# A change to a kernel

A Trainium2 kernel in raw Bass. Each change is traced through the code before it is run; then its result is given, and at the end why.

## The inputs

The reference program's inputs, by name, type and shape:

~~~text
x: float32 [16, 128, 128]
ctx_1024: float32 [16, 128, 128]
L0_xattn_Wq: float32 [128, 128]
L0_xattn_bq: float32 [128]
L0_xattn_Wk: float32 [128, 128]
L0_xattn_bk: float32 [128]
L0_xattn_Wv: float32 [128, 128]
L0_xattn_bv: float32 [128]
L0_xattn_Wo: float32 [128, 128]
L0_xattn_bo: float32 [128]
L0_ffn_Wr: float32 [128, 16]
L0_ffn_Wg: float32 [16, 128, 64]
L0_ffn_Wu: float32 [16, 128, 64]
L0_ffn_Wd: float32 [16, 64, 128]
L0_ffn_Sg: float32 [128, 128]
L0_ffn_Su: float32 [128, 128]
L0_ffn_Sd: float32 [128, 128]
~~~

## The kernel

This version passes the check below. Parts that the changes do not touch are left out, as marked.

~~~python
from contextlib import ExitStack
import numpy as np
import concourse.bass as bass
from concourse import mybir
F32 = mybir.dt.float32
F32R = mybir.dt.float32r
F16 = mybir.dt.float16
BF16 = mybir.dt.bfloat16
ALU = mybir.AluOpType
ACT = mybir.ActivationFunctionType
AX_X = mybir.AxisListType.X
P = 128
H, DH = 16, 8
HG = 4
NHG = H // HG
NB = 2
T = NB * P
E, FE = 16, 64
NCH = E * FE // P + 1
SHARED = NCH - 1
PAIRS = SHARED // 2
EPS = 1e-5
BIAS_A = 1000.0
BIAS_SCALE = 16384.0
SPLIT_SLOPES = 7
SMALL_SLOPES = 4
SROWS = 4 * DH
ZROWS = 96
AROWS = ZROWS + 2
def at_start(i):
    return isinstance(i, int) and i == 0
def slopes():
    hh = np.arange(1, H + 1, dtype=np.float32)
    return np.exp(-np.power(np.float32(5000.0), (hh - 1) / (H - 1) * np.float32(0.8))).astype(np.float32)
def constants():
    i = np.arange(P)
    dist = ((BIAS_A + np.abs(i[:, None] - i[None, :])) / BIAS_SCALE).astype(np.float16)
    return {"c_ident": np.eye(P, dtype=np.float32), "c_dist": dist}
def xattn_moe_kernel(nc, x, ctxT, wqkvoT, bqk, bv, bo, wgT, wuT, wd, wr, c_ident, c_dist, out):
    NG = x.shape[1] // NB
# ... lines 41 to 45 left out
    with stack:
        def sb(name, shape, dt=F32):
            return stack.enter_context(nc.sbuf_tensor(name, shape, dt))
        def psum(name, shape):
            return stack.enter_context(nc.psum_tensor(name, shape, F32))
        def sem(name):
            return stack.enter_context(nc.semaphore(name))
# ... lines 53 to 61 left out
        wr_hi, wr_lo = sb("wr_hi", [P, E], F32R), sb("wr_lo", [P, E], F32R)
        ident, ident16 = sb("ident", [P, P]), sb("ident16", [P, P], F16)
        dist16 = sb("dist16", [P, P], F16)
        slope_hi = sb("slope_hi", [P, SPLIT_SLOPES, P], F16)
        slope_lo = sb("slope_lo", [P, SPLIT_SLOPES, P], F16)
        slope_small = sb("slope_small", [P, SMALL_SLOPES, P], BF16)
        neg_half, eps_sb = sb("neg_half", [P, NB]), sb("eps_sb", [P, NB])
# ... lines 69 to 72 left out
        xn, xnT = sb("xn", [P, NB, P]), sb("xnT", [P, T])
        qk_parts = sb("qk_parts", [P, 4, 2, T], F16)
        stacks_sb = sb("stacks_sb", [AROWS, H, 2, T], F16)
        qs, ks = stacks_sb[:, :, 0], stacks_sb[:, :, 1]
        v_aug = sb("v_aug", [P, NB, 2, 4, 32])
        nmax = sb("nmax", [P, NB, H])
        nsplit = sb("nsplit", [P, NB, 2, H], F16)
        nmT = sb("nmT", [2 * H, NB, P], F16)
        probs = sb("probs", [P, NB, H * P])
        pv_sb = sb("pv_sb", [P, 4 * P])
        rden = sb("rden", [P, 4, 4])
        attn, attnT = sb("attn", [P, P]), sb("attnT", [P, P])
        xb = sb("xb", [P, NB, P])
        stats2, mv2 = sb("stats2", [P, NB, 6]), sb("mv2", [P, NB, 2])
        ve2, rstd2 = sb("ve2", [P, NB]), sb("rstd2", [P, NB])
        x2n = sb("x2n", [P, NB, P])
        x2_hi, x2_lo = sb("x2_hi", [P, T], F32R), sb("x2_lo", [P, T], F32R)
        lmax, lsh, le = sb("lmax", [P, NB]), sb("lsh", [P, NB, E]), sb("le", [P, NB, E])
        lsum, lrec = sb("lsum", [P, NB]), sb("lrec", [P, NB])
        pr = sb("pr", [P, NB, E + 8])
        top8, drop8 = sb("top8", [P, NB, 8]), sb("drop8", [P, NB, 8])
        rest = sb("rest", [P, NB, E + 8])
        cw = sb("cw", [P, NB, E])
        cwT = sb("cwT", [E, T])
        crep = sb("crep", [P, NCH - 1, T])
        th, tg = sb("th", [P, 2, T]), sb("tg", [P, 2, T])
        hid = sb("hid", [P, NCH, T])
        carrier, pool_carrier = sb("carrier", [P, 1]), sb("pool_carrier", [P, 2])
        cw_dram = nc.dram_tensor("cw_dram", [NG, E, T], F32, kind="Internal").ap()
        ps_s = [psum("ps_s0", [P, 512]), psum("ps_s1", [P, 512])]
        ps_st = [psum("ps_st0", [P, 512]), psum("ps_st1", [P, 512])]
        ps_pv = psum("ps_pv", [P, 512])
        ps_up = [psum("ps_up0", [P, 2, T]), psum("ps_up1", [P, 2, T])]
        ps_dn = psum("ps_dn", [P, T])
        ps_nm = ps_s[0][0:2 * H, 0:P // 2].bitcast(F16)
        ps_qk, ps_v = ps_st[1], ps_s[1][:, 0:T]
        ps_x2T, ps_lg, ps_cwT = ps_st[0][:, 0:T], ps_st[0][:, T:T + NB * E], ps_pv[0:E, 0:T]
        ps_xT = ps_s[0][:, T:2 * T]
        ps_aT, ps_o = ps_pv[:, 0:P], ps_pv[:, P:2 * P]
        s_x, s_wqkvo, s_small, s_const, s_wexp = (sem(n) for n in ("s_x", "s_wqkvo", "s_small", "s_const", "s_wexp"))
        s_ctx, s_stack, s_cwd, s_crep, s_out = (sem(n) for n in ("s_ctx", "s_stack", "s_cwd", "s_crep", "s_out"))
        s_nm = [sem("s_nm0"), sem("s_nm1")]
        pool_setup, dve_setup, act_setup = sem("pool_setup"), sem("dve_setup"), sem("act_setup")
        xT_mm, qk_mm, v_mm, s_mm, nm_mm, st_mm, pv_mm, pvT_mm, aT_mm, o_mm, x2T_mm, lg_mm, cwT_mm, up_mm, dn_mm = (
            sem(n) for n in ("xT_mm", "qk_mm", "v_mm", "s_mm", "nm_mm", "st_mm", "pv_mm", "pvT_mm", "aT_mm", "o_mm",
                             "x2T_mm", "lg_mm", "cwT_mm", "up_mm", "dn_mm"))
        xT_sb, qkhi_sb, nm_sb, exp_sb, pvev_sb, aT_sb, x2hi_sb, lexp_sb, cwT_sb, tanh_sb = (
            sem(n) for n in ("xT_sb", "qkhi_sb", "nm_sb", "exp_sb", "pvev_sb", "aT_sb", "x2hi_sb", "lexp_sb", "cwT_sb",
                             "tanh_sb"))
        st1_sb, mv1_sb, xn_sb, qklo_sb, v_sb, max_sb, nh_sb, ns_sb, rden_sb, attn_sb, x1_sb, st2_sb, mv2_sb, x2n_sb = (
            sem(n) for n in ("st1_sb", "mv1_sb", "xn_sb", "qklo_sb", "v_sb", "max_sb", "nh_sb", "ns_sb", "rden_sb",
                             "attn_sb", "x1_sb", "st2_sb", "mv2_sb", "x2n_sb"))
        x2lo_sb, lmax_sb, lsh_sb, route_sb, cw_sb, tg_sb, hid_sb, y_sb = (
            sem(n) for n in ("x2lo_sb", "lmax_sb", "lsh_sb", "route_sb", "cw_sb", "tg_sb", "hid_sb", "y_sb"))
        ve1_sb, rstd1_sb, xb_sb, ve2_sb, rstd2_sb, hc_sb, pairs_sb, ctx_sb = (
            sem(n) for n in ("ve1_sb", "rstd1_sb", "xb_sb", "ve2_sb", "rstd2_sb", "hc_sb", "pairs_sb", "ctx_sb"))
        own = sem("pool_own")
        stack_pads = sem("stack_pads")
        LATE_DOWN = 5
        ROUTE = 6
        def run_steps(eng, step):
            step(0, 1, 2, 3)
            with eng.Fori(1, NG - 3) as k:
                step(k, k + 1, k + 2, k + 3)
            step(NG - 3, NG - 2, NG - 1, None)
            step(NG - 2, NG - 1, None, None)
            step(NG - 1, None, None, None)
        block = stack.enter_context(nc.Block())
        @block.sync
        def _(sp):
            def stacks(p):
                if not at_start(p):
                    sp.wait_ge(st_mm, 2 * NHG * p)
                sp.wait_ge(pairs_sb, 3 * p + 3)
                if at_start(p):
                    sp.wait_ge(stack_pads, 3)
                for t in range(4):
                    sp.dma_start(stacks_sb[DH * t:DH * (t + 1)].rearrange("d h k t -> d h (k t)"),
                                 qk_parts[:, t].rearrange("p k t -> p (k t)")).then_inc(s_stack, 16)
            def shift_rows(a, b):
                sp.wait_ge(nm_sb, 2 * a + b + 1)
                sp.dma_start(qs[ZROWS:AROWS, :, b * P:(b + 1) * P], nmT[:, b, :]).then_inc(s_nm[b], 16)
            def spread_weights(f):
                if not at_start(f):
                    sp.wait_ge(hc_sb, PAIRS * f)
                sp.wait_ge(cwT_sb, f + 1)
                sp.dma_start(cw_dram[f], cwT[:]).then_inc(s_cwd, 16)
                sp.wait_ge(s_cwd, 16 * f + 16)
                for odd in range(2):
                    src = bass.AP(cw_dram.tensor, f * (E * T) + odd * T, [[0, FE], [2 * T, E // 2], [1, T]])
                    sp.dma_start(crep[FE * odd:FE * (odd + 1), :, :], src).then_inc(s_crep, 16)
            def store(f):
                sp.wait_ge(y_sb, f + 1)
                sp.dma_start(out[:, bass.ds(f * NB, NB), :], x1_all[:, bass.ds(f * NB, NB), :]).then_inc(s_out, 16)
            def step(f, a, p, q):
                if a is not None:
                    shift_rows(a, 0)
                if f is not None:
                    spread_weights(f)
                if a is not None:
                    shift_rows(a, 1)
                if f is not None and not at_start(f):
                    store(f - 1)
                if p is not None:
                    stacks(p)
            sp.dma_start(x_all[:, 0:NB, :], x[:, 0:NB, :]).then_inc(s_x, 16)
# ... lines 179 to 199 left out
        def _(pe):
            mm = nc.tensor.matmul
            def project_x(p):
                pe.wait_ge(xn_sb, p + 1)
                if at_start(p):
                    pe.wait_ge(s_const, 32)
                for b in range(NB):
                    last = nc.tensor.transpose(ps_xT[:, b * P:(b + 1) * P], xn[:, b, :], ident[:])
                last.then_inc(xT_mm, 1)
            def project_q(p):
                pe.wait_ge(xT_sb, p + 1)
                if at_start(p):
                    pe.wait_ge(dve_setup, 2)
                    pe.wait_ge(s_wqkvo, 32)
                mm(ps_qk[:, 0:T], wT[:, 0, :], xnT[:], start=True, stop=True)
            def project_k(p):
                if at_start(p):
                    pe.wait_ge(s_ctx, 16)
                elif isinstance(p, int) and p == 1:
                    pe.wait_ge(s_ctx, 32)
                mm(ps_qk[:, T:2 * T], wT[:, 1, :], ctx_all[:, bass.ds(p * T, T)], start=True, stop=True).then_inc(qk_mm, 1)
            def project_v(p):
                pe.wait_ge(ctx_sb, p + 1)
                if not at_start(p):
                    pe.wait_ge(max_sb, 2 * NHG * p)
                for b in range(NB):
                    last = mm(ps_v[:, b * P:(b + 1) * P], ctx_g[:, b * P:(b + 1) * P], wT[:, 2, :], start=True, stop=True)
                last.then_inc(v_mm, 1)
            def scores(a, b, g, p=None):
                bank, n = ps_s[g % 2], 2 * NHG * a + NHG * b + g
                if b == 0 and g == 0:
                    pe.wait_ge(s_stack, 64 * a + 64)
                    if p is not None:
                        pe.wait_ge(xT_sb, p + 1)
                    if at_start(a):
                        pe.wait_ge(own, 8)
                        pe.wait_ge(stack_pads, 3)
                elif b == 0 and g == 1:
                    pe.wait_ge(v_sb, a + 1)
                else:
                    pe.wait_ge(max_sb, n - 1)
                    if b == 1 and g == 0:
                        pe.wait_ge(nm_sb, 2 * a + 1)
                if g == 0:
                    mm(bank[:], dist16[:], slope_hi[:, 0:HG, :], start=True, stop=False, skip_group_check=True)
                for h in range(HG * g, HG * g + HG):
                    o = (h - HG * g) * P
                    last = mm(bank[:, o:o + P], qs[0:ZROWS, h, b * P:(b + 1) * P], ks[0:ZROWS, h, b * P:(b + 1) * P],
                              start=(g > 0), stop=True, skip_group_check=True)
                last.then_inc(s_mm, 1)
            def shift_T(a, b):
                pe.wait_ge(ns_sb, 2 * a + b + 1)
                nc.tensor.transpose(ps_nm, nsplit[:, b, :, :].rearrange("p s h -> p (s h)"), ident16[:]).then_inc(nm_mm, 1)
            def scores_T(a, b, g, f=None, p=None):
                bank = ps_st[g % 2]
                if f is not None:
                    pe.wait_ge(lsh_sb, f + 1)
                if p is not None:
                    pe.wait_ge(qklo_sb, 2 * p + 2)
                if at_start(a) and b == 0:
                    if g >= 2:
                        pe.wait_ge(exp_sb, g - 1)
                else:
                    pe.wait_ge(exp_sb, 2 * NHG * a + NHG * b + g - 1)
                if g == 0:
                    pe.wait_ge(s_nm[b], 16 * a + 16)
                h0, first = HG * g, True
                n_split = min(max(SPLIT_SLOPES - h0, 0), HG)
                n_small = min(max(SPLIT_SLOPES + SMALL_SLOPES - h0, 0), HG) - n_split
                if n_split:
                    for part in (slope_hi, slope_lo):
                        mm(bank[:, 0:n_split * P], dist16[:], part[:, h0:h0 + n_split, :], start=first, stop=False,
                           skip_group_check=True)
                        first = False
                if n_small:
                    j = h0 + n_split - SPLIT_SLOPES
                    mm(bank[:, n_split * P:(n_split + n_small) * P], dist16[:], slope_small[:, j:j + n_small, :],
                       start=first, stop=False, skip_group_check=True)
                    first = False
                for h in range(h0, h0 + HG):
                    o = (h - h0) * P
                    last = mm(bank[:, o:o + P], ks[:, h, b * P:(b + 1) * P], qs[:, h, b * P:(b + 1) * P],
                              start=first, stop=True, skip_group_check=True)
                    first = False
                last.then_inc(st_mm, 1)
            def weigh_values(a, b, f=None):
                pe.wait_ge(exp_sb, 2 * NHG * a + NHG * (b + 1))
                if b == 0:
                    pe.wait_ge(v_sb, a + 1)
                if f is not None:
                    pe.wait_ge(cwT_sb, f + 1)
                if not (at_start(a) and b == 0):
                    pe.wait_ge(x1_sb, 2 * a + b)
                for r in range(2):
                    n = (3, 1)[r]
                    for c in range(4):
                        h = 3 * c if r == 0 else 12 + c
                        last = mm(ps_pv[32 * c:32 * c + 32, r * 3 * P:(r * 3 + n) * P], v_aug[:, b, r, c, :],
                                  probs[:, b, h * P:(h + n) * P], start=True, stop=True, skip_group_check=True)
                last.then_inc(pv_mm, 1)
            def values_T(a, b):
                pe.wait_ge(pvev_sb, 2 * a + b + 1)
                for l in range(4):
                    last = nc.tensor.transpose(ps_pv[:, l * P:(l + 1) * P], pv_sb[:, l * P:(l + 1) * P], ident[:])
                last.then_inc(pvT_mm, 1)
            def attention_T(a, b):
                pe.wait_ge(attn_sb, 2 * a + b + 1)
                nc.tensor.transpose(ps_aT, attn[:], ident[:]).then_inc(aT_mm, 1)
            def project_out(a, b):
                pe.wait_ge(aT_sb, 2 * a + b + 1)
                mm(ps_o, attnT[:], wT[:, 3, :], start=True, stop=True).then_inc(o_mm, 1)
            def expert_in_T(f):
                pe.wait_ge(x2n_sb, NB * f + NB)
                for b in range(NB):
                    last = nc.tensor.transpose(ps_x2T[:, b * P:(b + 1) * P], x2n[:, b, :], ident[:])
                last.then_inc(x2T_mm, 1)
            def router(f):
                for b in range(NB):
                    for n, (u, w) in enumerate(((x2_lo, wr_hi), (x2_hi, wr_lo), (x2_hi, wr_hi))):
                        last = mm(ps_lg[:, b * E:(b + 1) * E], u[:, b * P:(b + 1) * P], w[:], start=(n == 0), stop=(n == 2))
                last.then_inc(lg_mm, 1)
            def weights_T(f):
                pe.wait_ge(cw_sb, f + 1)
                for b in range(NB):
                    last = nc.tensor.transpose(ps_cwT[:, b * P:(b + 1) * P], cw[:, b, :], ident[:])
                last.then_inc(cwT_mm, 1)
            def up(f, c):
                if c == 0:
                    pe.wait_ge(x2hi_sb, f + 1)
                    if at_start(f):
                        pe.wait_ge(act_setup, 3)
                        pe.wait_ge(dve_setup, 5)
                if not (at_start(f) and c < 2):
                    pe.wait_ge(hid_sb, NCH * f + max(c - 1, 0))
                gate_up = ((wg_hi, wg_lo), (wu_hi, wu_lo))
                for k, weights in enumerate(gate_up):
                    for n, w in enumerate(weights):
                        mm(ps_up[c % 2][:, k, :], w[:, c, :], x2_hi[:], start=(k == 0 and n == 0), stop=False,
                           skip_group_check=True)
                if c == 0:
                    pe.wait_ge(x2lo_sb, f + 1)
                for k, (hi, _) in enumerate(gate_up):
                    last = mm(ps_up[c % 2][:, k, :], hi[:, c, :], x2_lo[:], start=False, stop=True, skip_group_check=True)
                last.then_inc(up_mm, 1)
            def down(f, chunks):
                for c in chunks:
                    if c == 0:
                        if at_start(f):
                            pe.wait_ge(pool_setup, 1)
                        else:
                            pe.wait_ge(y_sb, f)
                    if c == SHARED:
                        pe.wait_ge(hid_sb, NCH * f + NCH)
                    elif c % 2 == 0:
                        pe.wait_ge(hc_sb, PAIRS * f + c // 2 + 1)
                    for b in range(NB):
                        last = mm(ps_dn[:, b * P:(b + 1) * P], hid[:, c, b * P:(b + 1) * P], wd_sb[:, c, :],
                                  start=(c == 0 and b == 0), stop=(c == SHARED), skip_group_check=True)
                    last.then_inc(dn_mm, 1)
            def step(f, a, p, q):
                fs, as_, ps, qs_ = f is not None, a is not None, p is not None, q is not None
                late = fs and not at_start(f)
                def late_down(*chunks):
                    if late: down(f - 1, chunks)
                if as_: scores(a, 0, 0, p)
                late_down(5)
                if as_: scores(a, 0, 1)
                if ps:
                    project_q(p)
                    project_k(p)
                if as_: scores(a, 0, 2)
                if fs: expert_in_T(f)
                if as_: scores(a, 0, 3)
                late_down(6)
                if fs:
                    up(f, 0)
                    up(f, 1)
                if as_: shift_T(a, 0)
                if fs: router(f)
                late_down(7)
                if fs:
                    up(f, 2)
                    up(f, 3)
                if as_:
                    scores_T(a, 0, 0, f=f)
                    scores(a, 1, 0)
                    scores_T(a, 0, 1, p=p)
                    scores(a, 1, 1)
                late_down(8)
                if fs: weights_T(f)
                if as_:
                    scores_T(a, 0, 2)
                    scores(a, 1, 2)
                if fs: up(f, 4)
                if as_:
                    scores_T(a, 0, 3)
                    scores(a, 1, 3)
                if as_: weigh_values(a, 0, f)
                if as_: shift_T(a, 1)
                if fs: up(f, 5)
                if as_: values_T(a, 0)
                if fs: up(f, 6)
                if ps: project_v(p)
                if as_:
                    attention_T(a, 0)
                    scores_T(a, 1, 0)
                    project_out(a, 0)
                    scores_T(a, 1, 1)
                if fs: up(f, 7)
                if as_: scores_T(a, 1, 2)
                if qs_: project_x(q)
                if as_: scores_T(a, 1, 3)
                if fs: down(f, (0, 1))
                if as_:
                    weigh_values(a, 1)
                if fs: down(f, (2,))
                if as_: values_T(a, 1)
                if fs: down(f, (3, 4))
                if as_: attention_T(a, 1)
                if fs: up(f, 8)
                if as_: project_out(a, 1)
            step(None, None, None, 0)
            step(None, None, 0, 1)
            step(None, 0, 1, 2)
            run_steps(pe, step)
            down(NG - 1, range(LATE_DOWN, NCH))
        @block.scalar
        def _(act):
            fn = nc.scalar.activation
            def x_T(p):
                act.wait_ge(xT_mm, p + 1)
                fn(xnT[:], ps_xT, ACT.Copy).then_inc(xT_sb, 1)
            def qk_high(p):
                act.wait_ge(qk_mm, p + 1)
                if at_start(p):
                    act.wait_ge(dve_setup, 2)
                else:
                    act.wait_ge(s_stack, 64 * p)
                for k in range(2):
                    fn(qk_parts[:, 0, k, :], ps_qk[:, k * T:(k + 1) * T], ACT.Identity, bias=bqk_sb[:, k:k + 1]).then_inc(qkhi_sb, 1)
            def shift_copy(a, b):
                act.wait_ge(nm_mm, 2 * a + b + 1)
                if not at_start(a):
                    act.wait_ge(s_nm[b], 16 * a)
                fn(nmT[:, b, :], ps_nm, ACT.Copy).then_inc(nm_sb, 1)
            def exponential(a, b, g):
                act.wait_ge(st_mm, 2 * NHG * a + NHG * b + g + 1)
                if g == 0 and not at_start(a):
                    act.wait_ge(pv_mm, 2 * a + b - 1)
                fn(probs[:, b, g * HG * P:(g + 1) * HG * P], ps_st[g % 2][:], ACT.Exp).then_inc(exp_sb, 1)
            def values_copy(a, b):
                act.wait_ge(pv_mm, 2 * a + b + 1)
                if not (at_start(a) and b == 0):
                    act.wait_ge(pvT_mm, 2 * a + b)
                fn(pv_sb[:], ps_pv[:], ACT.Copy).then_inc(pvev_sb, 1)
            def attention_copy(a, b):
                act.wait_ge(aT_mm, 2 * a + b + 1)
                if not (at_start(a) and b == 0):
                    act.wait_ge(o_mm, 2 * a + b)
                fn(attnT[:], ps_aT, ACT.Copy).then_inc(aT_sb, 1)
            def x2_high(f):
                act.wait_ge(x2T_mm, f + 1)
                if not at_start(f):
                    act.wait_ge(up_mm, NCH * f)
                fn(x2_hi[:], ps_x2T, ACT.Copy).then_inc(x2hi_sb, 1)
            def router_exp(f):
                act.wait_ge(lsh_sb, f + 1)
                if not at_start(f):
                    act.wait_ge(route_sb, ROUTE * f)
                fn(le[:], lsh[:], ACT.Exp).then_inc(lexp_sb, 1)
            def weights_copy(f):
                act.wait_ge(cwT_mm, f + 1)
                if not at_start(f):
                    act.wait_ge(s_cwd, 16 * f)
                fn(cwT[:], ps_cwT, ACT.Copy).then_inc(cwT_sb, 1)
            def tanh(f, c):
                act.wait_ge(up_mm, NCH * f + c + 1)
                if not (at_start(f) and c < 2):
                    act.wait_ge(tg_sb, NCH * f + max(c - 1, 0))
                fn(th[:, c % 2, :], ps_up[c % 2][:, 0, :], ACT.Tanh, scale=0.5).then_inc(tanh_sb, 1)
            def step(f, a, p, q):
                fs, as_, ps, qs_ = f is not None, a is not None, p is not None, q is not None
                if fs: x2_high(f)
                if ps: qk_high(p)
                if fs: tanh(f, 0)
                if as_: shift_copy(a, 0)
                if fs:
                    tanh(f, 1)
                    router_exp(f)
                    tanh(f, 2)
                if as_: exponential(a, 0, 0)
                if fs: tanh(f, 3)
                if as_: exponential(a, 0, 1)
                if fs: weights_copy(f)
                if as_: exponential(a, 0, 2)
                if fs: tanh(f, 4)
                if as_:
                    exponential(a, 0, 3)
                    shift_copy(a, 1)
                    values_copy(a, 0)
                if fs:
                    tanh(f, 5)
                    tanh(f, 6)
                if as_:
                    attention_copy(a, 0)
                    exponential(a, 1, 0)
                    exponential(a, 1, 1)
                if fs: tanh(f, 7)
                if as_: exponential(a, 1, 2)
                if qs_: x_T(q)
                if as_:
                    exponential(a, 1, 3)
                    values_copy(a, 1)
                    attention_copy(a, 1)
                if fs: tanh(f, 8)
            nc.scalar.preload_act_table(ACT.Exp)
            step(None, None, None, 0)
            step(None, None, 0, 1)
            act.wait_ge(s_wexp, 64)
            fn(wg_hi[:], wg_sb[:], ACT.Copy).then_inc(act_setup, 1)
            fn(wu_hi[:], wu_sb[:], ACT.Copy).then_inc(act_setup, 1)
            fn(wr_hi[:], wr_sb[:], ACT.Copy).then_inc(act_setup, 1)
            step(None, 0, 1, 2)
            run_steps(act, step)
        @block.vector
        def _(dve):
            v = nc.vector
            def carry_wait():
                v.memset(carrier[:], 0.0)
            def norm1_stats(p):
                if at_start(p):
                    dve.wait_ge(s_x, 16)
                elif isinstance(p, int) and p == 1:
                    dve.wait_ge(s_x, 32)
                for b in range(NB):
                    v.bn_stats(stats1[:, b, :], x_all[:, p * NB + b, :]).then_inc(st1_sb, 1)
            def norm1_mean(p):
                dve.wait_ge(st1_sb, NB * p + NB)
                if not at_start(p):
                    dve.wait_ge(ve1_sb, p)
                carry_wait()
                for b in range(NB):
                    v.bn_aggr(mv1[:, b, :], stats1[:, b, :]).then_inc(mv1_sb, 1)
            def norm1(p):
                dve.wait_ge(rstd1_sb, p + 1)
                dve.wait_ge(mv1_sb, NB * p + NB)
                if not at_start(p):
                    dve.wait_ge(xT_mm, p)
                for b in range(NB):
                    last = v.tensor_scalar(xn[:, b, :], x_all[:, p * NB + b, :], mv1[:, b, 0:1], rstd1[:, b:b + 1],
                                           ALU.subtract, ALU.mult)
                last.then_inc(xn_sb, 1)
            def qk_low(p, k):
                dve.wait_ge(qkhi_sb, 2 * p + 2)
                if not at_start(p):
                    dve.wait_ge(s_stack, 64 * p)
                v.scalar_tensor_tensor(out=qk_parts[:, 1, k, :], in0=ps_qk[:, k * T:(k + 1) * T], scalar=bqk_sb[:, k:k + 1],
                                       in1=qk_parts[:, 0, k, :], op0=ALU.add, op1=ALU.subtract).then_inc(qklo_sb, 1)
            def values(p):
                dve.wait_ge(v_mm, p + 1)
                if not at_start(p):
                    dve.wait_ge(pv_mm, 2 * p)
                for b in range(NB):
                    for r, (h0, n) in enumerate(((0, 3), (12, 1))):
                        w = n * DH
                        src = ps_v[:, b * P + h0 * DH:b * P + h0 * DH + 4 * w].rearrange("p (c w) -> p c w", c=4)
                        bias = bv_rep[:, h0 * DH:h0 * DH + 4 * w].rearrange("p (c w) -> p c w", c=4)
                        last = v.tensor_tensor(v_aug[:, b, r, :, 0:w], src, bias, ALU.add)
                last.then_inc(v_sb, 1)
            def row_max(a, b, g):
                dve.wait_ge(s_mm, 2 * NHG * a + NHG * b + g + 1)
                v.tensor_reduce(nmax[:, b, HG * g:HG * g + HG], ps_s[g % 2][:].rearrange("p (h j) -> p h j", h=HG), AX_X, ALU.max,
                                negate=True).then_inc(max_sb, 1)
            def max_high(a, b):
                dve.wait_ge(max_sb, 2 * NHG * a + NHG * (b + 1))
                v.tensor_copy(nsplit[:, b, 0, :], nmax[:, b, :]).then_inc(nh_sb, 1)
            def max_low(a, b):
                dve.wait_ge(nh_sb, 2 * a + b + 1)
                v.tensor_tensor(nsplit[:, b, 1, :], nmax[:, b, :], nsplit[:, b, 0, :], ALU.subtract).then_inc(ns_sb, 1)
            def row_sums(a, b):
                dve.wait_ge(pvT_mm, 2 * a + b + 1)
                row = ps_pv[:].ap[0]
                v.reciprocal(rden[:], bass.AP(ps_pv, 24, [list(row), [P, 4], [32, 4]])).then_inc(rden_sb, 1)
            def normalise(a, b):
                row = ps_pv[:].ap[0]
                dve.wait_ge(rden_sb, 2 * a + b + 1)
                if not (at_start(a) and b == 0):
                    dve.wait_ge(aT_mm, 2 * a + b)
                v.tensor_tensor(attn[:, 0:96].rearrange("p (c l d) -> p l c d", c=4, l=3),
                                bass.AP(ps_pv, 0, [list(row), [P + DH, 3], [32, 4], [1, DH]]),
                                rden[:, 0:3, :].unsqueeze(3).to_broadcast([P, 3, 4, DH]), ALU.mult)
                v.tensor_tensor(attn[:, 96:128].rearrange("p (c d) -> p c d", c=4),
                                bass.AP(ps_pv, 3 * P, [list(row), [32, 4], [1, DH]]),
                                rden[:, 3, :].unsqueeze(2).to_broadcast([P, 4, DH]), ALU.mult).then_inc(attn_sb, 1)
            def residual1(a, b):
                dve.wait_ge(o_mm, 2 * a + b + 1)
                dve.wait_ge(xb_sb, a + 1)
                v.tensor_tensor(x1_all[:, a * NB + b, :], ps_o, xb[:, b, :], ALU.add).then_inc(x1_sb, 1)
            def norm2_stats(a, b):
                dve.wait_ge(x1_sb, 2 * a + b + 1)
                carry_wait()
                v.bn_stats(stats2[:, b, :], x1_all[:, a * NB + b, :]).then_inc(st2_sb, 1)
            def norm2_mean(a, b):
                dve.wait_ge(st2_sb, 2 * a + b + 1)
                if not at_start(a):
                    dve.wait_ge(ve2_sb, 2 * a + b - 1)
                carry_wait()
                v.bn_aggr(mv2[:, b, :], stats2[:, b, :]).then_inc(mv2_sb, 1)
            def norm2(a, b):
                dve.wait_ge(rstd2_sb, 2 * a + b + 1)
                dve.wait_ge(mv2_sb, 2 * a + b + 1)
                if not at_start(a):
                    dve.wait_ge(x2T_mm, a)
                v.tensor_scalar(x2n[:, b, :], x1_all[:, a * NB + b, :], mv2[:, b, 0:1], rstd2[:, b:b + 1],
                                ALU.subtract, ALU.mult).then_inc(x2n_sb, 1)
            def x2_low(f):
                dve.wait_ge(x2hi_sb, f + 1)
                if not at_start(f):
                    dve.wait_ge(up_mm, NCH * f)
                v.tensor_tensor(x2_lo[:], ps_x2T, x2_hi[:].bitcast(F32), ALU.subtract).then_inc(x2lo_sb, 1)
            logits = ps_lg.rearrange("p (b e) -> p b e", b=NB)
            def router_max(f):
                dve.wait_ge(lg_mm, f + 1)
                v.tensor_reduce(lmax[:], logits, AX_X, ALU.max).then_inc(lmax_sb, 1)
            def router_shift(f):
                if not at_start(f):
                    dve.wait_ge(lexp_sb, f)
                dve.wait_ge(lmax_sb, f + 1)
                v.tensor_tensor(lsh[:], logits, lmax[:].unsqueeze(2).to_broadcast([P, NB, E]), ALU.subtract).then_inc(lsh_sb, 1)
            def route(f, i):
                if i == 0:
                    dve.wait_ge(lexp_sb, f + 1)
                else:
                    dve.wait_ge(route_sb, ROUTE * f + i)
                if i == 0:
                    last = v.tensor_reduce(lsum[:], le[:], AX_X, ALU.add)
                elif i == 1:
                    last = v.reciprocal(lrec[:], lsum[:])
                elif i == 2:
                    last = v.tensor_tensor(pr[:, :, 0:E], le[:], lrec[:].unsqueeze(2).to_broadcast([P, NB, E]), ALU.mult)
                elif i == 3:
                    carry_wait()
                    for b in range(NB):
                        last = v.max(top8[:, b, :], pr[:, b, 0:E])
                elif i == 4:
                    last = v.tensor_copy(drop8[:, :, 0:2], top8[:, :, 0:2])
                elif i == 5:
                    carry_wait()
                    for b in range(NB):
                        last = v.match_replace(rest[:, b, :], drop8[:, b, :], pr[:, b, :], 0.0)
                else:
                    if not at_start(f):
                        dve.wait_ge(cwT_mm, f)
                    v.tensor_tensor(cw[:], pr[:, :, 0:E], rest[:, :, 0:E], ALU.subtract).then_inc(cw_sb, 1)
                    return
                last.then_inc(route_sb, 1)
            def gate(f, c):
                dve.wait_ge(tanh_sb, NCH * f + c + 1)
                v.scalar_tensor_tensor(out=tg[:, c % 2, :], in0=th[:, c % 2, :], scalar=1.0, in1=ps_up[c % 2][:, 0, :],
                                       op0=ALU.add, op1=ALU.mult).then_inc(tg_sb, 1)
            def hidden(f, c):
                dve.wait_ge(tg_sb, NCH * f + c + 1)
                v.tensor_tensor(hid[:, c, :], tg[:, c % 2, :], ps_up[c % 2][:, 1, :], ALU.mult).then_inc(hid_sb, 1)
            def residual2(f):
                dve.wait_ge(dn_mm, NCH * f + NCH)
                x1 = x1_all[:, bass.ds(f * NB, NB), :]
                v.tensor_tensor(x1, ps_dn[:].rearrange("p (b d) -> p b d", b=NB), x1, ALU.add).then_inc(y_sb, 1)
            def step(f, a, p, q):
                fs, as_, ps, qs_ = f is not None, a is not None, p is not None, q is not None
                if as_: row_max(a, 0, 0)
                if fs: norm2(f, 1)
                if as_:
                    row_max(a, 0, 1)
                    row_max(a, 0, 2)
                if fs: x2_low(f)
                if as_:
                    row_max(a, 0, 3)
                    max_high(a, 0)
                    max_low(a, 0)
                if fs:
                    gate(f, 0)
                    hidden(f, 0)
                    gate(f, 1)
                    router_max(f)
                    hidden(f, 1)
                    router_shift(f)
                if ps: qk_low(p, 0)
                if fs: route(f, 0)
                if ps: qk_low(p, 1)
                if fs:
                    route(f, 1)
                    gate(f, 2)
                    route(f, 2)
                    hidden(f, 2)
                    route(f, 3)
                if as_: row_max(a, 1, 0)
                if fs: route(f, 4)
                if qs_: norm1_stats(q)
                if fs:
                    route(f, 5)
                    gate(f, 3)
                    route(f, 6)
                if as_: row_max(a, 1, 1)
                if fs: hidden(f, 3)
                if as_: row_max(a, 1, 2)
                if qs_: norm1_mean(q)
                if as_: row_max(a, 1, 3)
                if fs: gate(f, 4)
                if as_: max_high(a, 1)
                if fs: hidden(f, 4)
                if as_: max_low(a, 1)
                if fs:
                    if not at_start(f): residual2(f - 1)
                if qs_: norm1(q)
                if fs:
                    gate(f, 5)
                    hidden(f, 5)
                if as_:
                    row_sums(a, 0)
                    normalise(a, 0)
                if fs:
                    gate(f, 6)
                    hidden(f, 6)
                if as_: residual1(a, 0)
                if fs: gate(f, 7)
                if as_: norm2_stats(a, 0)
                if fs: hidden(f, 7)
                if as_:
                    norm2_mean(a, 0)
                    row_sums(a, 1)
                    norm2(a, 0)
                    normalise(a, 1)
                if ps: values(p)
                if as_:
                    residual1(a, 1)
                    norm2_stats(a, 1)
                if fs: gate(f, 8)
                if as_: norm2_mean(a, 1)
                if fs: hidden(f, 8)
            v.memset(stacks_sb[0:ZROWS, 0:H // 2].bitcast(F32), 0.0).then_inc(stack_pads, 1)
            v.memset(stacks_sb[0:ZROWS, H // 2:].bitcast(F32), 0.0).then_inc(stack_pads, 1)
            v.memset(ks[ZROWS:AROWS, :, :], 1.0).then_inc(stack_pads, 1)
            dve.wait_ge(s_wqkvo, 32)
            v.tensor_scalar(wT[:, 0, :], wT[:, 0, :], q_scale, None, ALU.mult).then_inc(dve_setup, 1)
            v.tensor_scalar(bqk_sb[:, 0:1], bqk_sb[:, 0:1], q_scale, None, ALU.mult).then_inc(dve_setup, 1)
            step(None, None, None, 0)
            step(None, None, 0, 1)
            dve.wait_ge(act_setup, 3)
            v.tensor_tensor(wg_lo[:], wg_sb[:], wg_hi[:].bitcast(F32), ALU.subtract).then_inc(dve_setup, 1)
            v.tensor_tensor(wu_lo[:], wu_sb[:], wu_hi[:].bitcast(F32), ALU.subtract).then_inc(dve_setup, 1)
            v.tensor_tensor(wr_lo[:], wr_sb[:], wr_hi[:].bitcast(F32), ALU.subtract).then_inc(dve_setup, 1)
            step(None, 0, 1, 2)
# ... lines 752 to 754 left out
        def _(pool):
            g = nc.gpsimd
            def carry_wait(place):
                g.tensor_tensor(pool_carrier[:, place:place + 1], neg_half[:, 0:1], neg_half[:, 0:1], ALU.add)
            def inverse_deviation1(q):
                pool.wait_ge(mv1_sb, NB * q + NB)
                g.tensor_tensor(ve1[:], mv1[:, :, 1], eps_sb[:], ALU.add).then_inc(ve1_sb, 1)
                pool.wait_ge(ve1_sb, q + 1)
                if not at_start(q):
                    pool.wait_ge(xn_sb, q)
                g.tensor_tensor(rstd1[:], ve1[:], neg_half[:], ALU.pow).then_inc(rstd1_sb, 1)
            def inverse_deviation2(a, b):
                pool.wait_ge(mv2_sb, 2 * a + b + 1)
                g.tensor_tensor(ve2[:, b:b + 1], mv2[:, b, 1:2], eps_sb[:, b:b + 1], ALU.add).then_inc(ve2_sb, 1)
                pool.wait_ge(ve2_sb, 2 * a + b + 1)
                if not at_start(a):
                    pool.wait_ge(x2n_sb, 2 * a + b - 1)
                g.tensor_tensor(rstd2[:, b:b + 1], ve2[:, b:b + 1], neg_half[:, b:b + 1], ALU.pow).then_inc(rstd2_sb, 1)
            def add_bo(a):
                if at_start(a):
                    pool.wait_ge(s_small, 32)
                    pool.wait_ge(s_x, 32)
                else:
                    pool.wait_ge(x1_sb, 2 * a)
                for b in range(NB):
                    last = g.tensor_tensor(xb[:, b, :], x_all[:, a * NB + b, :], bo_rep[:], ALU.add)
                last.then_inc(xb_sb, 1)
            def copy_ctx(p):
                if at_start(p):
                    pool.wait_ge(s_ctx, 16)
                else:
                    if isinstance(p, int) and p == 1:
                        pool.wait_ge(s_ctx, 32)
                    pool.wait_ge(v_mm, p)
                carry_wait(0)
                g.tensor_copy(ctx_g[:], ctx_all[:, bass.ds(p * T, T)]).then_inc(ctx_sb, 1)
            def pair_parts(p):
                pool.wait_ge(qkhi_sb, 2 * p + 2)
                pool.wait_ge(qklo_sb, 2 * p + 2)
                if not at_start(p):
                    pool.wait_ge(s_stack, 64 * p)
                carry_wait(1)
                g.tensor_copy(qk_parts[:, 2:4, 1, :], qk_parts[:, 0:2, 1, :]).then_inc(pairs_sb, 1)
                for i in range(2):
                    g.tensor_copy(qk_parts[:, 2 + i, 0, :], qk_parts[:, 1 - i, 0, :]).then_inc(pairs_sb, 1)
            def weigh_experts(f, pair):
                if pair == 0:
                    pool.wait_ge(s_crep, 32 * f + 32)
                pool.wait_ge(hid_sb, NCH * f + 2 * pair + 2)
                h2, c2 = hid[:, 2 * pair:2 * pair + 2, :], crep[:, 2 * pair:2 * pair + 2, :]
                g.tensor_tensor(h2, h2, c2, ALU.mult).then_inc(hc_sb, 1)
            def step(f, a, p, q):
                if f is not None and not at_start(f):
                    weigh_experts(f - 1, PAIRS - 1)
                if p is not None:
                    pair_parts(p)
                if q is not None:
                    inverse_deviation1(q)
                if a is not None:
                    add_bo(a)
                if p is not None:
                    copy_ctx(p)
                if f is not None:
                    for pair in range(PAIRS - 1):
                        weigh_experts(f, pair)
                if a is not None:
                    inverse_deviation2(a, 0)
                    inverse_deviation2(a, 1)
# ... lines 823 to 846 left out
def kernel(x, ctx_1024, L0_xattn_Wq, L0_xattn_bq, L0_xattn_Wk, L0_xattn_bk, L0_xattn_Wv, L0_xattn_bv, L0_xattn_Wo,
# ... lines 848 to 851 left out
    def rows(a):
        return np.ascontiguousarray(a)
    def by_dim(w):
        return np.asarray(w).reshape(H, DH, -1).transpose(2, 1, 0).reshape(P, P)
    x, ctx = np.asarray(x), np.asarray(ctx_1024)
    B = x.shape[0]
# ... lines 858 to 874 left out
    aps = {n: nc.dram_tensor(f"in_{n}", a.shape, mybir.dt.from_np(a.dtype), kind="ExternalInput").ap()
           for n, a in arrays.items()}
    out = nc.dram_tensor("out_y", (P, B, P), F32, kind="ExternalOutput").ap()
# ... lines 878 to 881 left out
~~~

## The check

Each version is built for the chip and then run in the instruction-level simulator with its race detector on. The run must end, and the outputs must be finite and agree with the reference within bounds. A version can fail by a data race, a semaphore race, a deadlock, NaN or inf, wrong values, a read of memory that it has not written, or a refusal by the build. The simulator fills memory that was never written with NaN and refuses most reads of bytes that still belong to an earlier tile.

## Change 1, to the kernel above

~~~diff
--- before.py
+++ after.py
@@ -104,7 +104,7 @@
         ps_pv = psum("ps_pv", [P, 512])
         ps_up = [psum("ps_up0", [P, 2, T]), psum("ps_up1", [P, 2, T])]
         ps_dn = psum("ps_dn", [P, T])
-        ps_nm = ps_s[0][0:2 * H, 0:P // 2].bitcast(F16)
+        ps_nm = ps_pv[0:2 * H, T:T + P // 2].bitcast(F16)
         ps_qk, ps_v = ps_st[1], ps_s[1][:, 0:T]
         ps_x2T, ps_lg, ps_cwT = ps_st[0][:, 0:T], ps_st[0][:, T:T + NB * E], ps_pv[0:E, 0:T]
         ps_xT = ps_s[0][:, T:2 * T]
@@ -128,7 +128,7 @@
             sem(n) for n in ("ve1_sb", "rstd1_sb", "xb_sb", "ve2_sb", "rstd2_sb", "hc_sb", "pairs_sb", "ctx_sb"))
         own = sem("pool_own")
         stack_pads = sem("stack_pads")
-        LATE_DOWN = 5
+        LATE_DOWN = 3
         ROUTE = 6
         def run_steps(eng, step):
             step(0, 1, 2, 3)
@@ -238,8 +238,6 @@
                     pe.wait_ge(v_sb, a + 1)
                 else:
                     pe.wait_ge(max_sb, n - 1)
-                    if b == 1 and g == 0:
-                        pe.wait_ge(nm_sb, 2 * a + 1)
                 if g == 0:
                     mm(bank[:], dist16[:], slope_hi[:, 0:HG, :], start=True, stop=False, skip_group_check=True)
                 for h in range(HG * g, HG * g + HG):
@@ -249,6 +247,8 @@
                 last.then_inc(s_mm, 1)
             def shift_T(a, b):
                 pe.wait_ge(ns_sb, 2 * a + b + 1)
+                if b == 1:
+                    pe.wait_ge(nm_sb, 2 * a + 1)
                 nc.tensor.transpose(ps_nm, nsplit[:, b, :, :].rearrange("p s h -> p (s h)"), ident16[:]).then_inc(nm_mm, 1)
             def scores_T(a, b, g, f=None, p=None):
                 bank = ps_st[g % 2]
@@ -286,6 +286,7 @@
                 pe.wait_ge(exp_sb, 2 * NHG * a + NHG * (b + 1))
                 if b == 0:
                     pe.wait_ge(v_sb, a + 1)
+                    pe.wait_ge(nm_sb, 2 * a + 2)
                 if f is not None:
                     pe.wait_ge(cwT_sb, f + 1)
                 if not (at_start(a) and b == 0):
@@ -318,8 +319,10 @@
                     for n, (u, w) in enumerate(((x2_lo, wr_hi), (x2_hi, wr_lo), (x2_hi, wr_hi))):
                         last = mm(ps_lg[:, b * E:(b + 1) * E], u[:, b * P:(b + 1) * P], w[:], start=(n == 0), stop=(n == 2))
                 last.then_inc(lg_mm, 1)
-            def weights_T(f):
+            def weights_T(f, a):
                 pe.wait_ge(cw_sb, f + 1)
+                if a is not None:
+                    pe.wait_ge(nm_sb, 2 * a + 2)
                 for b in range(NB):
                     last = nc.tensor.transpose(ps_cwT[:, b * P:(b + 1) * P], cw[:, b, :], ident[:])
                 last.then_inc(cwT_mm, 1)
@@ -362,59 +365,57 @@
                 def late_down(*chunks):
                     if late: down(f - 1, chunks)
                 if as_: scores(a, 0, 0, p)
-                late_down(5)
+                late_down(3)
                 if as_: scores(a, 0, 1)
                 if ps:
                     project_q(p)
                     project_k(p)
                 if as_: scores(a, 0, 2)
                 if fs: expert_in_T(f)
+                late_down(4)
                 if as_: scores(a, 0, 3)
+                if fs: up(f, 0)
+                if as_: scores(a, 1, 0)
+                if fs: up(f, 1)
+                late_down(5)
+                if as_:
+                    scores(a, 1, 1)
+                    shift_T(a, 0)
+                if fs: router(f)
+                if as_: scores(a, 1, 2)
+                if fs: up(f, 2)
                 late_down(6)
-                if fs:
-                    up(f, 0)
-                    up(f, 1)
-                if as_: shift_T(a, 0)
-                if fs: router(f)
+                if as_: scores(a, 1, 3)
+                if fs: up(f, 3)
                 late_down(7)
-                if fs:
-                    up(f, 2)
-                    up(f, 3)
                 if as_:
                     scores_T(a, 0, 0, f=f)
-                    scores(a, 1, 0)
+                    shift_T(a, 1)
                     scores_T(a, 0, 1, p=p)
-                    scores(a, 1, 1)
+                if fs: up(f, 4)
+                if as_: scores_T(a, 0, 2)
                 late_down(8)
-                if fs: weights_T(f)
-                if as_:
-                    scores_T(a, 0, 2)
-                    scores(a, 1, 2)
-                if fs: up(f, 4)
-                if as_:
-                    scores_T(a, 0, 3)
-                    scores(a, 1, 3)
-                if as_: weigh_values(a, 0, f)
-                if as_: shift_T(a, 1)
+                if fs: weights_T(f, a)
+                if as_: scores_T(a, 0, 3)
                 if fs: up(f, 5)
-                if as_: values_T(a, 0)
+                if as_:
+                    scores_T(a, 1, 0)
+                    weigh_values(a, 0, f)
+                    scores_T(a, 1, 1)
+                    values_T(a, 0)
+                    scores_T(a, 1, 2)
+                if ps: project_v(p)
+                if as_:
+                    scores_T(a, 1, 3)
+                    attention_T(a, 0)
                 if fs: up(f, 6)
-                if ps: project_v(p)
-                if as_:
-                    attention_T(a, 0)
-                    scores_T(a, 1, 0)
-                    project_out(a, 0)
-                    scores_T(a, 1, 1)
+                if as_: project_out(a, 0)
+                if qs_: project_x(q)
+                if fs: down(f, (0,))
+                if as_: weigh_values(a, 1)
                 if fs: up(f, 7)
-                if as_: scores_T(a, 1, 2)
-                if qs_: project_x(q)
-                if as_: scores_T(a, 1, 3)
-                if fs: down(f, (0, 1))
-                if as_:
-                    weigh_values(a, 1)
-                if fs: down(f, (2,))
                 if as_: values_T(a, 1)
-                if fs: down(f, (3, 4))
+                if fs: down(f, (1, 2))
                 if as_: attention_T(a, 1)
                 if fs: up(f, 8)
                 if as_: project_out(a, 1)
@@ -481,36 +482,35 @@
                 fs, as_, ps, qs_ = f is not None, a is not None, p is not None, q is not None
                 if fs: x2_high(f)
                 if ps: qk_high(p)
-                if fs: tanh(f, 0)
+                if fs:
+                    tanh(f, 0)
+                    tanh(f, 1)
                 if as_: shift_copy(a, 0)
                 if fs:
-                    tanh(f, 1)
                     router_exp(f)
                     tanh(f, 2)
-                if as_: exponential(a, 0, 0)
-                if fs: tanh(f, 3)
-                if as_: exponential(a, 0, 1)
+                    tanh(f, 3)
+                if as_:
+                    exponential(a, 0, 0)
+                    shift_copy(a, 1)
+                    exponential(a, 0, 1)
+                if fs: tanh(f, 4)
+                if as_: exponential(a, 0, 2)
                 if fs: weights_copy(f)
-                if as_: exponential(a, 0, 2)
-                if fs: tanh(f, 4)
-                if as_:
-                    exponential(a, 0, 3)
-                    shift_copy(a, 1)
+                if as_: exponential(a, 0, 3)
+                if fs: tanh(f, 5)
+                if as_:
+                    exponential(a, 1, 0)
                     values_copy(a, 0)
-                if fs:
-                    tanh(f, 5)
-                    tanh(f, 6)
-                if as_:
+                    exponential(a, 1, 1)
+                    exponential(a, 1, 2)
+                    exponential(a, 1, 3)
                     attention_copy(a, 0)
-                    exponential(a, 1, 0)
-                    exponential(a, 1, 1)
+                if fs: tanh(f, 6)
+                if qs_: x_T(q)
+                if as_: values_copy(a, 1)
                 if fs: tanh(f, 7)
-                if as_: exponential(a, 1, 2)
-                if qs_: x_T(q)
-                if as_:
-                    exponential(a, 1, 3)
-                    values_copy(a, 1)
-                    attention_copy(a, 1)
+                if as_: attention_copy(a, 1)
                 if fs: tanh(f, 8)
             nc.scalar.preload_act_table(ACT.Exp)
             step(None, None, None, 0)
@@ -675,53 +675,54 @@
                 if as_:
                     row_max(a, 0, 3)
                     max_high(a, 0)
-                    max_low(a, 0)
+                if fs: gate(f, 0)
+                if as_: max_low(a, 0)
+                if fs: hidden(f, 0)
+                if as_: row_max(a, 1, 0)
                 if fs:
-                    gate(f, 0)
-                    hidden(f, 0)
                     gate(f, 1)
+                if as_: row_max(a, 1, 1)
+                if fs:
+                    hidden(f, 1)
                     router_max(f)
-                    hidden(f, 1)
+                if as_: row_max(a, 1, 2)
+                if fs:
                     router_shift(f)
+                    gate(f, 2)
                 if ps: qk_low(p, 0)
+                if fs: hidden(f, 2)
+                if as_: row_max(a, 1, 3)
                 if fs: route(f, 0)
+                if as_: max_high(a, 1)
+                if fs: route(f, 1)
+                if as_: max_low(a, 1)
+                if fs: route(f, 2)
                 if ps: qk_low(p, 1)
                 if fs:
-                    route(f, 1)
-                    gate(f, 2)
-                    route(f, 2)
-                    hidden(f, 2)
                     route(f, 3)
-                if as_: row_max(a, 1, 0)
-                if fs: route(f, 4)
+                    gate(f, 3)
+                    route(f, 4)
+                    hidden(f, 3)
+                    route(f, 5)
                 if qs_: norm1_stats(q)
                 if fs:
-                    route(f, 5)
-                    gate(f, 3)
                     route(f, 6)
-                if as_: row_max(a, 1, 1)
-                if fs: hidden(f, 3)
-                if as_: row_max(a, 1, 2)
+                    gate(f, 4)
                 if qs_: norm1_mean(q)
-                if as_: row_max(a, 1, 3)
-                if fs: gate(f, 4)
-                if as_: max_high(a, 1)
-                if fs: hidden(f, 4)
-                if as_: max_low(a, 1)
                 if fs:
+                    hidden(f, 4)
                     if not at_start(f): residual2(f - 1)
+                    gate(f, 5)
                 if qs_: norm1(q)
-                if fs:
-                    gate(f, 5)
-                    hidden(f, 5)
+                if fs: hidden(f, 5)
                 if as_:
                     row_sums(a, 0)
                     normalise(a, 0)
+                if fs: gate(f, 6)
+                if as_: residual1(a, 0)
                 if fs:
-                    gate(f, 6)
                     hidden(f, 6)
-                if as_: residual1(a, 0)
-                if fs: gate(f, 7)
+                    gate(f, 7)
                 if as_: norm2_stats(a, 0)
                 if fs: hidden(f, 7)
                 if as_:
~~~

### Trace

1. Hunks, in order.
 - `ps_nm` moves from the `ps_s[0]` bank to `ps_pv[0:32, 256:320]` viewed as F16.
 - `LATE_DOWN` goes from 5 to 3.
 - `scores` loses `wait_ge(nm_sb, 2a+1)`. `shift_T` gains it for b=1.
 - `weigh_values` (b=0) and `weights_T` gain `nm_sb >= 2a+2`.
 - The PE step is reordered: b=1 scores come before the first `scores_T`, `shift_T(a,1)` follows `scores_T(a,0,0)`, and the down and up chunks move.
 - The ACT step is reordered: shift copies, exps, tanhs, `x_T`.
 - The DVE step is reordered: b=1 row maxima come early, with gates, routes and `qk_low` moved.

2. `ps_nm` shape and legality. Column 256 starts at byte 1024 of the bank. 64 fp32 columns give 128 fp16 columns on 32 partitions, the shape of the transpose of `nsplit` (128 by 32). The run is even and word aligned, so each element lands at its own address, as the Trainium skill states for 2-byte transposes on its PSUM page. The output is one quadrant, inside one bank.

3. Can that transpose spoil an accumulation in `ps_pv`? Its flag clears the bits of quadrant 0 in the bank. Every matmul there has `start=True, stop=True` (`weigh_values`, `project_out`), and the rest are transposes. No sum stays open across it.

4. Does `shift_T(a,0)` collide with the last readers of that bank? ACT's `attention_copy(a-1,1)` precedes `project_out(a-1,1)` through `aT_sb`. DVE's `residual1(a-1,1)` reads `ps_o`; `norm2_stats(a-1,1)` waits for its `x1_sb`, and `max_low(a,0)` comes later on DVE. `shift_T` waits `ns_sb >= 2a+1`, so both readers are done.

5. Next accesses to the bank within the step. ACT reads in `shift_copy(a,0)`; `shift_T(a,1)` waits `nm_sb >= 2a+1`. ACT reads again in `shift_copy(a,1)`; the next PE write is `weights_T`, which waits `nm_sb >= 2a+2`, or with f None `weigh_values(a,0)`, which waits the same. `weights_copy` reads `ps_cwT`, and `weigh_values` waits `cwT_sb >= f+1`. For the last step (a None), `weights_T` waits on `cw_sb`, which is later on DVE than `residual1(NG-1,1)`. With a=0 the values are 1 and 2; with a=5 they are 11 and 12. Every edge is present.

6. Rest of `ps_pv`. `weigh_values(a,0)`, then `values_copy`, then `values_T` (waits `pvev_sb`), then `row_sums` and `normalise`, then `attention_T` (waits `attn_sb`). The PE work between them is `scores_T` in `ps_st` and `project_v` in `ps_s[1]`, other banks. `weigh_values(a,1)` waits `x1_sb >= 2a+1`, which covers `residual1(a,0)`.

7. The removed wait in `scores(a,1,0)`. It protected `ps_nm` in `ps_s[0]`, which no longer lives there. The remaining wait is `max_sb >= 8a+3`, so `row_max(a,0,2)` has read bank 0. For `scores(a,1,2)` it is 8a+5, past `row_max(a,1,0)`. In `ps_s[0]`, `project_x(q)` waits `xn_sb`, which DVE raises after `row_max(a,1,3)`. In `ps_s[1]`, `project_v(p)` waits `max_sb >= 8p`, which with p=a+1 is the same row max. The next `scores` waits on `xT_sb` and `v_sb`.

8. `ps_st`. `scores_T(a,0,0)` waits `lsh_sb`, so the logits in `ps_st[0]` are read. `scores_T(a,0,1)` waits `qklo_sb >= 2p+2`, so `ps_qk` is read. `project_q` and `expert_in_T` of the next step follow `weigh_values(a,1)`, which waited `exp_sb >= 8a+8`, so both banks are drained. `scores_T(a,1,0)` waits 8a+3: the b=0, g=2 exp is done.

9. Is `hid` overwritten before a late down reads it? `hidden(f,c)` needs `up(f,c)` through tanh and gate, and the skill's TensorE page has matmuls complete in program order. Down 3 and 4 precede up 0; down 5 follows up 1 but precedes up 2; down 6 precedes up 3; down 7 precedes up 4; down 8 precedes up 5. Chunk c of f-1 is always read before `up(f,c)`. Odd chunk 3 relies on the `hc_sb` wait made at chunk 2 in the previous step. In the tail, `range(3, 9)` continues after `(0,)` and `(1, 2)`, so every group gets nine `dn_mm` increments.

10. SBUF reuse with the new orders. `max_high(a,b)` rewrites `nsplit[:, b]` only after new `s_mm` values, which PE raises after `shift_T(a-1,b)`. `shift_rows(a,b)` writes the qs rows after `nm_sb`, hence after all of `scores_T(a-1)`; `scores` reads only `0:ZROWS`. `tg` alternates safely: each hidden c-2 precedes gate c (hidden 1 before gate 3, hidden 3 before gate 5), and gate c waits for it through tanh c and up c, whose `hid_sb` wait covers hidden c-2. `probs[:, 1]` is guarded by `pv_mm >= 2a`, and `v_aug` by `pv_mm >= 2p`.

11. Deadlock, first part of a middle step. PE `up(f,0)`, then `scores(a,1,0)` feed DVE `gate(f,0)` and `row_max(a,1,0)`. `shift_T(a,0)` needs `max_low(a,0)`, which lies before `hidden(f,0)` and needs nothing later. `router` follows; DVE `router_max` comes after `hidden(f,1)`, whose up is already issued. `router_shift` releases ACT `router_exp`, then tanh 2 with `up(f,2)` behind `scores(a,1,2)`, which needs only 8a+5. No cycle.

12. Could SP block b=1? SP does `shift_rows(a,0)`, `spread_weights(f)`, `shift_rows(a,1)`. `spread_weights` waits `cwT_sb`; PE reaches `weights_T` after `scores_T(a,0,2)`, before `scores_T(a,1,0)` needs `s_nm[1]`. `weights_T` needs `cw_sb` (route 6, after gate 3 and hidden 3, both served by `up(f,3)`) and `shift_copy(a,1)`, which ACT runs between exp 0 and exp 1. That copy needs `shift_T(a,1)`, which waits on `max_low(a,1)`, after route 1. All lie earlier.

13. Second part. ACT runs exp(1,0), `values_copy(a,0)`, exp(1,1); PE runs `scores_T(a,1,0)`, `weigh_values`, `scores_T(a,1,1)`, `values_T`, and `scores_T(a,1,3)` needs exp(1,1) only. ACT then waits in `attention_copy(a,0)`; `attention_T` needs `normalise(a,0)`, which on DVE precedes gate 6, the gate that needs tanh 6 behind that copy. PE up 6 needs hidden 4. `residual1(a,0)` releases `weigh_values(a,1)`, then `values_copy(a,1)`, then tanh 7 with up 7 behind it. Down 0 needs `y_sb >= f`, from `residual2(f-1)` before gate 5; Down 8 was issued before. Pool reaches `weigh_experts(f, 0..2)` after `pair_parts` and `inverse_deviation1`, all fed by earlier DVE work. Up 8 needs hidden 6. The chain completes.

14. Startup and tail. In `step(None,0,1,2)` the f parts vanish; `scores_T(0,0,g)` uses the short waits, and `shift_T(0,0)` follows the `own >= 8` wait. The preparation of `ident16` is partly left out, as are the final residual and store lines; the diff leaves those alone. All counts keep one incrementing engine and rise in the same order per engine.

15. Weighing: no unordered access, cycle or illegal operand was found. The riskiest new access is the fp16 transpose into the shared `ps_pv` bank, closed by `pe.wait_ge(nm_sb, 2 * a + 2)` in `weights_T` and `weigh_values` and by `ns_sb` at its front. Residual doubt lies in the long four-engine reorder. The forecast is a pass.

Verdict before the run: it passes the check (chance of passing: 88 in 100).

### Result

The version passed the check.

## Why change 1 passed

A near version failed with a data race:

~~~text
PsumBankConflict: PSUM bank conflict (core 0): PE WRITE(ps_pv) and the earlier Activation READ(ps_pv) both use PSUM bank 4, partitions 0-31, and nothing orders them: the earlier instruction is Activation instruction #35 and engine PE is only synchronized with Activation instructions through #34.
Prior Instruction I-1660 : ACT Activation wait:S[s_nm1]>=16 out=[dt.float16@nmT_set+128:[[256, 32], [1, 128]]] in=[dt.float16@ps_pv_set+512:[[1024, 32], [1, 128]], 0, 1, 0] func=ActivationFunctionType.Copy  update:S[nm_sb]++1
[cut]
~~~

From that version to this one:

~~~diff
--- before.py
+++ after.py
@@ -320,6 +320,8 @@
                         last = mm(ps_lg[:, b * E:(b + 1) * E], u[:, b * P:(b + 1) * P], w[:], start=(n == 0), stop=(n == 2))
                 last.then_inc(lg_mm, 1)
-            def weights_T(f):
+            def weights_T(f, a):
                 pe.wait_ge(cw_sb, f + 1)
+                if a is not None:
+                    pe.wait_ge(nm_sb, 2 * a + 2)
                 for b in range(NB):
                     last = nc.tensor.transpose(ps_cwT[:, b * P:(b + 1) * P], cw[:, b, :], ident[:])
@@ -394,5 +396,5 @@
                 if as_: scores_T(a, 0, 2)
                 late_down(8)
-                if fs: weights_T(f)
+                if fs: weights_T(f, a)
                 if as_: scores_T(a, 0, 3)
                 if fs: up(f, 5)
~~~

The change puts `ps_nm` into the `ps_pv` bank, so ACT's `shift_copy(a, 1)` now reads the bank that `weights_T` writes through `ps_cwT`. The columns differ (256 to 319 against 0 to 255), but both touch partitions 0-15 of one bank. The Trainium skill's PSUM page counts a conflict by bank and 32-partition quadrant, not by address, and the message applies the same rule.

The closing line is `pe.wait_ge(nm_sb, 2 * a + 2)` in `weights_T`. The near version lacks it. Its named reader waits for `S[s_nm1]>=16` and writes `nmT` at offset 128, which is `shift_copy(1, 1)`. The PE writer is likely `weights_T(0)` in `step(0, 1, 2, 3)`.

There `scores_T(1, 0, 2)` waits `exp_sb` at 9, which covers `exponential(1, 0, 0)`. ACT runs `shift_copy(a, 1)` directly after that, which fits "synchronized with Activation instructions through #34" and reader #35. `cw_sb` adds nothing, since DVE's path to `route(f, 6)` does not wait on that copy.

The matching wait in `weigh_values` comes after `weights_T`, too late for that write. It adds no order even where `f` is None: the `exp_sb` wait above it, 8a+4 for b=0, covers `exponential(a, 0, 3)`, which ACT runs after `shift_copy(a, 1)`. In the old kernel `ps_nm` lay in `ps_s[0]`, where the `nm_sb` wait in `scores` guarded `shift_copy(a, 0)`; `shift_copy(a, 1)` was covered by the `exp_sb` wait of `scores_T(a, 1, 2)`, which precedes the bank's next write.

The trace in hindsight. Step 5 decided it: it names `shift_copy(a,1)` against `weights_T` and the wait `nm_sb >= 2a+2`, the pair the near run fits. One step has false words. Step 13: "`pair_parts` and `inverse_deviation1`, all fed by earlier DVE work". `pair_parts` also waits `qkhi_sb`, raised by ACT, and for later groups `s_stack`, raised by DMA. Both come earlier, so the conclusion stands. The counts recomputed in steps 5, 7, 8, 9 and 13 agree with the code. The run settles the doubt about the four-engine reorder, in the simulator only; a chip run is not run. Step 14 names left-out lines (`ident16`, final residual, store) and rests on the diff not touching them.

To carry over. When a small PSUM tile moves into another bank, check that each later writer of that bank and quadrant, even in disjoint columns, waits for the tile's last reader, starting with the first writer in issue order.
